# A change to a kernel

A Trainium2 kernel in raw Bass. Each change is traced through the code before it is run; then its result is given, and at the end why.

## The inputs

From the reference program:

~~~python
kernel_name = 'mk_conv_seq_d2_conv_nhwc64_0f0246'
~~~

The reference program's inputs, by name, type and shape:

~~~text
x: float32 [8, 256, 256, 64]
L0_conv_qkv_w: float32 [192, 64]
L0_conv_qkv_b: float32 [192]
L0_conv_proj_w: float32 [64, 64]
L0_conv_proj_b: float32 [64]
L0_conv_logit_scale: float32 [4, 1, 1]
L0_conv_cpb_w1: float32 [512, 2]
L0_conv_cpb_b1: float32 [512]
L0_conv_cpb_w2: float32 [4, 512]
L0_conv_norm1_g: float32 [64]
L0_conv_norm1_b: float32 [64]
L0_conv_norm2_g: float32 [64]
L0_conv_norm2_b: float32 [64]
L0_conv_fc1_w: float32 [256, 64]
L0_conv_fc1_b: float32 [256]
L0_conv_fc2_w: float32 [64, 256]
L0_conv_fc2_b: float32 [64]
L1_conv_w_real: float32 [64, 128, 128]
L1_conv_w_imag: float32 [64, 128, 128]
~~~

## The kernel

This version passes the check below. Parts that the changes do not touch are left out, as marked.

~~~python
from collections import namedtuple
from contextlib import ExitStack
import numpy as np
import concourse.bass as bass
from concourse import mybir
F32 = mybir.dt.float32
ALU = mybir.AluOpType
ACT = mybir.ActivationFunctionType
AX = mybir.AxisListType
P = 128
C = 64
HEADS, HD = 4, 16
WIN = 4
HID = 256
ROWS = 16
CPS = 8
# ... lines 17 to 22 stand in the diff
MODES = 128
T = 256
Group = namedtuple("Group", "s off")
def shape_constants():
    ax = np.arange(-(WIN - 1), WIN, dtype=np.float32)
# ... lines 28 to 49 left out
    amp = np.where(m == 0, 1.0, 2.0)[:, None] / T
    cr, ci = amp * np.cos(ang), -amp * np.sin(ang)
    dft = np.concatenate([fr, fi, -fi, fr], axis=1)
    inverse = np.concatenate([cr, ci], axis=1)
    average = np.concatenate([ma.T[:P], ma.T[P:]], axis=1)
# ... lines 55 to 61 stand in the diff
    NS = B * H // ROWS
    G = NS * GPS
    BL1, NCH = out.shape[0], C
    HALF = W // 2
    GC = HALF // GPS
    xr = x.rearrange("b h w c -> (b h) w c")
    yr = y.rearrange("b h c w -> (b h) c w")
    with ExitStack() as ctx:
        def sb(name, cols):
            return ctx.enter_context(nc.sbuf_tensor(name, [P, cols], F32))
        def sem(name):
            return ctx.enter_context(nc.semaphore(name))
        ps = ctx.enter_context(nc.psum_tensor("ps", [P, 8, 512], F32))
        arena = sb("arena", 2 * T * C)
        used = [0]
        def carve(cols):
            a = used[0]
            used[0] += cols
            assert used[0] <= 2 * T * C
            return arena[:, a:a + cols]
        ident = carve(P)
        wqkv = carve(2 * 3 * C).rearrange("p (a n) -> p a n", a=2)
        wproj = carve(C)
# ... lines 85 to 94 stand in the diff
        cb1 = carve(4)
        cw2 = carve(4 * HEADS).rearrange("p (k h) -> p k h", k=4)
        hid = carve(4 * RELS).rearrange("p (k r) -> p k r", k=4)
# ... lines 98 to 111 stand in the diff
        oT = carve(SLOTS * P).rearrange("p (s g n) -> p s g n", s=SLOTS, g=4)
        nd, nsq = [carve(SC) for _ in range(2)], [carve(SC) for _ in range(2)]
        lsum, lssq, lrt, lrs = ([carve(SLOTS) for _ in range(2)] for _ in range(4))
        x1 = [carve(SC) for _ in range(2)]
        x1o2 = [carve(SC) for _ in range(2)]
        x1T = carve(PAIRS * P)
        hT = carve(2 * 2 * 512).rearrange("p (a k n) -> p a k n", a=2, k=2)
        h2 = carve(SC)
        yo = carve(SC)
        ystripe = carve(ROWS * HALF).rearrange("p (r q n) -> p r q n", r=ROWS, q=GPS)
# ... lines 122 to 125 left out
        amat = [sb(f"amat{i}", 512) for i in range(NB)]
        xch = [sb(f"xch{i}", 512) for i in range(NB)]
        orow = arena[:, :].rearrange("p (k n c) -> p k n c", k=2, c=C)
        att = ps[:, 0:4, :]
        S = att[:, :, 0:256].rearrange("p h (s m) -> p h s m", m=32)
# ... lines 131 to 137 stand in the diff
        squared, summed = sem("squared"), sem("summed")
        rooted, factor = sem("rooted"), sem("factor")
        qk_norm, v_put, xo_put = sem("qk_norm"), sem("v_put"), sem("xo_put")
        qkT_ps, qkT_sb = sem("qkT_ps"), sem("qkT_sb")
        S_ps, biased, maxed, shifted = sem("S_ps"), sem("biased"), sem("maxed"), sem("shifted")
        exped, prob_sum, probs, probT_sb = sem("exped"), sem("prob_sum"), sem("probs"), sem("probT_sb")
        pv_ps, oT_sb, proj_ps = sem("pv_ps"), sem("oT_sb"), sem("proj_ps")
        ln1_d, ln1_sq, ln1_ss, ln1_rt, ln1_n = (sem(f"ln1_{n}") for n in ("d", "sq", "ss", "rt", "n"))
        ln2_d, ln2_sq, ln2_ss, ln2_rt, ln2_n = (sem(f"ln2_{n}") for n in ("d", "sq", "ss", "rt", "n"))
        x1_sb, x1T_ps, x1T_sb = sem("x1_sb"), sem("x1T_ps"), sem("x1T_sb")
        fc1_ps, gelued, fc2_ps = sem("fc1_ps"), sem("gelued"), sem("fc2_ps")
        y_sb, yT_ps, yT_sb, y_out = sem("y_sb"), sem("yT_ps"), sem("yT_sb"), sem("y_out")
        w_in = [sem("w_in0"), sem("w_in1")]
        v_ps, v_sb, m_ps, m_sb = sem("v_ps"), sem("v_sb"), sem("m_ps"), sem("m_sb")
        m_out = [sem(f"m_out{i}") for i in range(NB)]
        ch_in = [sem(f"ch_in{i}") for i in range(NB)]
        o_ps, o_act, o_dve, rows_out = sem("o_ps"), sem("o_act"), sem("o_dve"), sem("rows_out")
        def there(g):
            return not isinstance(g.s, int) or 0 <= g.s * GPS + g.off < G
        def need(eng, s, per, g, n):
            if there(g):
                eng.wait_ge(s, g.s * (GPS * per) + (g.off * per + n))
        def over_groups(eng, step):
            for k in range(GPS):
                step(0, k)
            if NS > 1:
# ... lines 164 to 178 stand in the diff
            n = [0]
# ... lines 180 to 186 stand in the diff
            for h in range(HEADS):
                const(wproj[32 * h:32 * h + HD, :], proj_wt[h * HD:h * HD + HD, :])
            const(wproj[HD:HD + 1, :], proj_b)
# ... lines 190 to 197 stand in the diff
            const(cw1[0:2, :], cpb_w1t)
            const(cco[0:2, :], coords)
            const(cb1, cpb_b1)
            const(cw2, cpb_w2t.rearrange("(k p) h -> p k h", k=4))
            const(dftm[:, :], dft)
# ... lines 203 to 205 left out
            def mix_loads(c2, j, first):
                if not first:
                    sp.wait_ge(v_ps, c2 * 2 + (j - 1))
                sp.dma_start(wri[j][:, 0:P], w_real[bass.ds(c2 * 2 + j, 1)].rearrange("a m k -> (a m) k")).then_inc(w_in[j], 16)
                sp.dma_start(wri[j][:, P:2 * P], w_imag[bass.ds(c2 * 2 + j, 1)].rearrange("a m k -> (a m) k")).then_inc(w_in[j], 16)
            def mix_store(c2, j):
                sp.wait_ge(m_sb, c2 * 2 + j + 1)
                sp.dma_start(mix[bass.ds(c2 * 2 + j, 1)].rearrange("a p n -> (a p) n"), amat[j][:, :]).then_inc(m_out[j], 16)
# ... lines 214 to 222 left out
            def load_x(g):
                par = g.off % 2
# ... lines 225 to 227 left out
                src = xr[bass.ds(g.s * ROWS, ROWS)] if g.off < GPS else xr[bass.ds((g.s + 1) * ROWS, ROWS)]
                for sl in range(SLOTS):
                    c0 = (sl % 2) * HALF + q * GC + (sl // 2) * CPS
                    sp.dma_start(xin[par][:, sl, :], src[:, c0:c0 + CPS, :]).then_inc(x_in[par], 16)
            def store_y(s):
                need(sp, yT_sb, 1, Group(s, GPS - 1), 1)
                for a in range(2):
                    sp.dma_start(
                        yr[bass.ds(s * ROWS, ROWS), :, a * HALF:(a + 1) * HALF].rearrange("r c n -> c r n"),
                        ystripe[a * C:(a + 1) * C].rearrange("p r q n -> p r (q n)")).then_inc(y_out, 16)
            load_x(Group(0, 0))
            load_x(Group(0, 1))
            def step(s, k):
# ... lines 241 to 247 stand in the diff
            if NS > 2:
                with sp.Fori(1, NS - 1) as s:
                    for k in range(GPS):
                        step(s, k)
# ... lines 252 to 259 stand in the diff
            def channel_in(b, cq, j, before):
                if before is not None:
                    sp.wait_ge(o_ps, before)
                c = cq * NB + j
                sp.dma_start(amat[j][:, :], mix[bass.ds(c, 1)].rearrange("a p n -> (a p) n")).then_inc(ch_in[j], 16)
# ... lines 265 to 272 left out
        @block.tensor
        def _(pe):
            mm = pe.matmul
            pe.wait_ge(consts, consts_in)
# ... lines 277 to 291 stand in the diff
                    pe.wait_ge(v_sb, c2 * 2 + (j - 1))
                mm(mmb[j], wri[j][:, 0:P], dftm[:, 0:512], start=True, stop=False)
                mm(mmb[j], wri[j][:, P:2 * P], dftm[:, 512:1024], start=False, stop=True).then_inc(v_ps, 1)
            def mix_step2(c2, j, first):
# ... lines 296 to 298 left out
                for k in range(2):
                    for r in range(2):
                        ins = mm(ps[:, j, k * T:(k + 1) * T], vri[j][:, r * T + k * P:r * T + (k + 1) * P],
                                 invm[:, r * T:(r + 1) * T], start=(r == 0), stop=(r == 1))
                ins.then_inc(m_ps, 1)
# ... lines 304 to 307 left out
            with pe.Fori(1, NCH // 2) as c2:
                for j in range(2):
                    mix_step(c2, j, False)
# ... lines 311 to 405 stand in the diff
                                     qkT[32 * h:32 * h + HD, sl, 0, 32 * g:32 * g + 32],
                                     qkT[32 * h:32 * h + HD, sl, 1, 32 * g:32 * g + 32],
# ... lines 408 to 426 stand in the diff
                if not first:
                    pe.wait_ge(o_dve if j % 2 else o_act, cq * 2 + (b * (NCH // 2) + j // 2 - 1))
                for k in range(2):
                    for r in range(2):
                        ins = mm(ps[:, j, k * T:(k + 1) * T], amat[j][:, r * T + k * P:r * T + (k + 1) * P],
                                 xch[j][:, r * T:(r + 1) * T], start=(r == 0), stop=(r == 1))
                ins.then_inc(o_ps, 1)
# ... lines 434 to 437 left out
                    for j in range(NB):
                        channel(b, cq, j, False)
        @block.scalar
# ... lines 441 to 449 stand in the diff
                if not first:
                    act.wait_ge(m_ps, c2 * 2 + (j - 1))
                f(vri[j][:, :], mmb[j], ACT.Copy).then_inc(v_sb, 1)
            for j in range(2):
                mix_step(0, j, True)
            with act.Fori(1, NCH // 2) as c2:
# ... lines 456 to 472 stand in the diff
                    f(pr, pr, ACT.Exp).then_inc(exped, 1)
# ... lines 474 to 515 stand in the diff
                f(orow[:, :, :, bass.ds(cq * NB + j, 1)].rearrange("p k n c -> p (k n) c"),
                  ps[:, j, :].unsqueeze(2), ACT.Copy).then_inc(o_act, 1)
            act.wait_ge(y_out, 32 * NS)
# ... lines 519 to 532 left out
        @block.vector
        def _(dve):
            tt, ts = dve.tensor_tensor, dve.tensor_scalar
# ... lines 536 to 542 stand in the diff
            dve.wait_ge(made, 4)
            for k in range(4):
# ... lines 545 to 558 stand in the diff
                    dve.wait_ge(m_out[j], c2 * 16)
                tt(amat[j][:, :], ps[:, j, :], avgm[:, :], ALU.add).then_inc(m_sb, 1)
            for j in range(2):
                mix_step(0, j, True)
            with dve.Fori(1, NCH // 2) as c2:
                for j in range(2):
# ... lines 565 to 608 stand in the diff
                    dve.reciprocal(rn, rt).then_inc(factor, 1)
# ... lines 610 to 639 stand in the diff
                dve.tensor_copy(orow[:, :, :, bass.ds(cq * NB + j, 1)].rearrange("p k n c -> p (k n) c"),
                                ps[:, j, :].unsqueeze(2)).then_inc(o_dve, 1)
            dve.wait_ge(y_out, 32 * NS)
# ... lines 643 to 649 left out
        def _(pool):
            tt = pool.tensor_tensor
            pool.memset(ident, 0.0).then_inc(made_id, 1)
            pool.wait_ge(made_id, 1)
            pool.affine_select(out=ident, in_=ident, compare_op=ALU.not_equal, fill=1.0, base=0,
                               pattern=[[-1, P]], channel_multiplier=1).then_inc(made_id, 1)
# ... lines 656 to 668 stand in the diff
                if there(i1):
                    need(pool, maxed, 1, i1, 1)
# ... lines 671 to 712 stand in the diff
         "fc1_wt": t("fc1_w"), "fc1_b": cols("fc1_b"), "fc2_wt": t("fc2_w"), "fc2_b": row("fc2_b"),
         "w_real": np.asarray(inputs[L1 + "w_real"]), "w_imag": np.asarray(inputs[L1 + "w_imag"])}
    a.update(shape_constants())
# ... lines 716 to 732 left out
~~~

## The check

Each version is built for the chip and then run in the instruction-level simulator with its race detector on. The run must end, and the outputs must be finite and agree with the reference within bounds. A version can fail by a data race, a semaphore race, a deadlock, NaN or inf, wrong values, a read of memory that it has not written, or a refusal by the build. The simulator fills memory that was never written with NaN and refuses most reads of bytes that still belong to an earlier tile.

## Change 1, to the kernel above

~~~diff
--- before.py
+++ after.py
@@ -17,6 +17,7 @@
 SLOTS = 8
 PAIRS = SLOTS // 2
 GPS = 4
+LAG = 4
 OFF = -30000.0
 RELS = (2 * WIN - 1) ** 2
 KERNEL = 25
@@ -55,7 +56,7 @@
     return {"coords": coords, "pick": pick.reshape(RELS + 1, 32 * P),
             "dft": dft.astype(np.float32), "inverse": inverse.astype(np.float32),
             "average": average.astype(np.float32)}
-def swin_then_fourier(nc, x, qkv_wt, qkv_b, proj_wt, proj_b, logit_scale, cpb_w1t, cpb_b1, cpb_w2t,
+def swin_then_fourier(nc, x, qkv_wt, qkv_b, v_b, proj_wt, proj_b, logit_scale, cpb_w1t, cpb_b1, cpb_w2t,
                       n1g, n1b, n2g, n2b, fc1_wt, fc1_b, fc2_wt, fc2_b, w_real, w_imag,
                       coords, pick, dft, inverse, average, out, y, mix):
     B, H, W, _ = x.shape
@@ -85,10 +86,11 @@
         w1 = carve(2 * HID).rearrange("p (a n) -> p a n", a=2)
         b1 = carve(2)
         w2 = carve(2 * C).rearrange("p (k n) -> p k n", k=2)
-        bqkv = carve(3 * C)
+        bqk = carve(2 * C)
+        bvcol, pickb, wproj2 = carve(1), carve(P), carve(C)
         g1, o1, g2, o2, b2 = (carve(C) for _ in range(5))
         scale = carve(HEADS)
-        eps = carve(1)
+        eps, warm = carve(1), carve(1)
         relb = carve(HEADS * 32).rearrange("p (h m) -> p h m", h=HEADS)
         picks = carve(32 * P).rearrange("p (m q) -> p m q", m=32)
         cw1, cco = carve(512), carve(RELS)
@@ -98,14 +100,15 @@
         table = carve(HEADS)
         SC = SLOTS * C
         xin = [carve(SC).rearrange("p (s c) -> p s c", s=SLOTS) for _ in range(2)]
-        xo1 = [carve(SC) for _ in range(2)]
+        xo1 = [carve(SC) for _ in range(4)]
         xT = [carve(PAIRS * P).rearrange("p (s n) -> p s n", s=PAIRS) for _ in range(2)]
-        qkv = carve(SLOTS * 3 * C).rearrange("p (s n) -> p s n", s=SLOTS)
+        qk = carve(SLOTS * 2 * C).rearrange("p (s n) -> p s n", s=SLOTS)
         sq = carve(SLOTS * 2 * C)
         ss, rt, rn = (carve(SLOTS * 2 * HEADS) for _ in range(3))
         qkn = carve(SLOTS * 2 * P).rearrange("p (s k h d) -> p s k h d", s=SLOTS, k=2, h=HEADS)
         qkT = carve(SLOTS * 2 * P).rearrange("p (s k n) -> p s k n", s=SLOTS, k=2)
-        vpad = [carve(SLOTS * P).rearrange("p (s h d) -> p s h d", s=SLOTS, h=HEADS) for _ in range(2)]
+        vpad = [sb(f"vpad{i}", SLOTS * P)[:, :].rearrange("p (s h d) -> p s h d", s=SLOTS, h=HEADS)
+                for i in range(4)]
         prob = carve(HEADS * SLOTS * 32).rearrange("p (h s m) -> p h s m", h=HEADS, s=SLOTS)
         mx, sm, rs = (carve(HEADS * SLOTS) for _ in range(3))
         probT = carve(HEADS * SLOTS * 32).rearrange("p (h s n) -> p h s n", h=HEADS, s=SLOTS)
@@ -131,7 +134,8 @@
         PV = att[:, :, 256:512].rearrange("p g (s n) -> p g s n", n=32)
         mmb = [ps[:, 4, :], ps[:, 5, :]]
         acc, tr = ps[:, 6, :], ps[:, 7, :]
-        consts, made, set_up, made_id = sem("consts"), sem("made"), sem("set_up"), sem("made_id")
+        consts, made, set_up = sem("consts"), sem("made"), sem("set_up")
+        made_id, pick_made = sem("made_id"), sem("pick_made")
         x_in = [sem("x_in0"), sem("x_in1")]
         xT_ps, xT_sb = sem("xT_ps"), sem("xT_sb")
         qkv_ps, qkv_sb = sem("qkv_ps"), sem("qkv_sb")
@@ -164,15 +168,16 @@
                 with eng.Fori(1, NS) as s:
                     for k in range(GPS):
                         step(s, k)
-            for k in range(2):
+            for k in range(LAG):
                 step(NS, k)
+        last = Group(NS - 1, GPS - 1)
         def row(t):
             return t.unsqueeze(1).to_broadcast([P, SLOTS, C])
         def slots(t):
             return t.rearrange("p (s c) -> p s c", s=SLOTS)
         def per_slot(t):
             return t.unsqueeze(2).to_broadcast([P, SLOTS, C])
-        consts_in = 16 * 27
+        consts_in = 16 * 30
         block = ctx.enter_context(nc.Block())
         @block.sync
         def _(sp):
@@ -180,7 +185,7 @@
             def const(dst, src):
                 n[0] += 1
                 sp.dma_start(dst, src).then_inc(consts, 16)
-            sp.wait_ge(set_up, 6)
+            sp.wait_ge(set_up, 7)
             for a in range(2):
                 const(wqkv[a * C:a * C + C, a, :], qkv_wt)
                 const(w1[a * C:a * C + C, a, :], fc1_wt)
@@ -190,8 +195,9 @@
             const(b1, fc1_b)
             const(w2, fc2_wt.rearrange("(k p) n -> p k n", k=2))
             const(scale, logit_scale.partition_broadcast(P))
-            const(bqkv[:, 0:C], qkv_b[0, 0:C].partition_broadcast(P))
-            const(bqkv[:, 2 * C:3 * C], qkv_b[0, 2 * C:3 * C].partition_broadcast(P))
+            const(bqk[:, 0:C], qkv_b[0, 0:C].partition_broadcast(P))
+            for h in range(HEADS):
+                const(bvcol[32 * h:32 * h + HD, :], v_b[h * HD:h * HD + HD, :])
             for dst, src in ((g1, n1g), (o1, n1b), (g2, n2g), (o2, n2b), (b2, fc2_b)):
                 const(dst, src[0, :].partition_broadcast(P))
             const(picks[0:RELS + 1], pick.rearrange("r (m q) -> r m q", m=32))
@@ -241,7 +247,7 @@
                 if k < 2 or not isinstance(s, int) or s < NS - 1:
                     if there(Group(s, k + 2)):
                         load_x(Group(s, k + 2))
-                if k == 1 and not (isinstance(s, int) and s == 0):
+                if k == GPS - 1 and not (isinstance(s, int) and s == 0):
                     store_y(s - 1)
             for k in range(GPS):
                 step(0, k)
@@ -252,8 +258,8 @@
             if NS > 1:
                 for k in range(GPS):
                     step(NS - 1, k)
-            step(NS, 0)
-            step(NS, 1)
+            for k in range(LAG):
+                step(NS, k)
             sp.wait_ge(y_out, 32 * NS)
             for j in range(2):
                 sp.wait_ge(m_out[j], 16 * (NCH // 2))
@@ -277,15 +283,17 @@
             for k in range(4):
                 mm(acc[:, k * RELS:(k + 1) * RELS], cw1[0:2, k * P:(k + 1) * P], cco[0:2, :],
                    start=True, stop=True).then_inc(made, 1)
-            pe.wait_ge(set_up, 7)
+            pe.wait_ge(set_up, 8)
             for k in range(4):
                 ins = mm(tr[0:RELS, 0:HEADS], hid[:, k, :], cw2[:, k, :], start=(k == 0), stop=(k == 3))
             ins.then_inc(made, 1)
-            pe.wait_ge(set_up, 9)
+            pe.wait_ge(set_up, 10)
             for m in range(32):
                 ins = mm(acc.rearrange("p (m h) -> p m h", h=HEADS)[:, m, :], picks[0:RELS + 1, m, :],
                          table[0:RELS + 1, :], start=True, stop=True)
             ins.then_inc(made, 1)
+            pe.wait_ge(made_id, 12)
+            mm(tr[:, 0:C], pickb, wproj, start=True, stop=True).then_inc(made, 1)
             def mix_step(c2, j, first):
                 pe.wait_ge(w_in[j], c2 * 32 + 32)
                 if not first:
@@ -311,95 +319,21 @@
                 for j in range(2):
                     mix_step2(c2, j, False)
             pe.wait_ge(m_sb, NCH)
-            pe.wait_ge(set_up, 10)
-            pe.wait_ge(made_id, 7)
+            pe.wait_ge(set_up, 14)
+            pe.wait_ge(made_id, 11)
             def step(s, k):
-                i0, i1, i2 = Group(s, k), Group(s, k - 1), Group(s, k - 2)
+                i0, i1, i2, i3, i4, i5 = (Group(s, k - d) for d in range(6))
                 par = k % 2
-                if there(i0):
-                    pe.wait_ge(x_in[par], s * (2 * SLOTS * 16) + (k // 2 + 1) * SLOTS * 16)
-                    need(pe, x1T_sb, 1, i1._replace(off=k - 2), 1)
-                    for p in range(PAIRS):
-                        ins = pe.transpose(tr[:, p * P:(p + 1) * P],
-                                           xin[par][:, 2 * p:2 * p + 2, :].rearrange("p s c -> p (s c)"), ident)
-                    ins.then_inc(xT_ps, 1)
-                if there(i2):
-                    need(pe, x1T_sb, 1, i2, 1)
-                    for j in range(4):
-                        if j < 2:
-                            need(pe, qkT_sb, 4, i1, 3 + j)
-                        else:
-                            need(pe, gelued, 4, i2, j - 1)
-                        mm(mmb[j % 2], w1[:, j // 2, (j % 2) * P:(j % 2 + 1) * P], x1T,
-                           start=True, stop=True).then_inc(fc1_ps, 1)
-                if there(i0):
-                    need(pe, xT_sb, 1, i0, 1)
-                    for p in range(PAIRS):
-                        if p < 2:
-                            need(pe, gelued, 4, i2, 3 + p)
-                            if not there(i2):
-                                need(pe, qkT_sb, 4, i1, 3 + p)
-                        else:
-                            need(pe, qkv_sb, 4, i0, p - 1)
-                        mm(mmb[p % 2][:, 0:6 * C], xT[par][:, p, :], wqkv.rearrange("p a n -> p (a n)"),
-                           start=True, stop=True).then_inc(qkv_ps, 1)
-                if there(i2):
-                    need(pe, gelued, 4, i2, 4)
-                    for sl in range(SLOTS):
-                        for kk in range(2):
-                            ins = mm(acc[:, sl * C:(sl + 1) * C],
-                                     hT[:, sl % 2, kk, (sl // 2) * P:(sl // 2 + 1) * P], w2[:, kk, :],
-                                     start=(kk == 0), stop=(kk == 1))
-                    ins.then_inc(fc2_ps, 1)
-                if there(i1):
-                    pe.wait_ge(made_id, 7)
-                    need(pe, probT_sb, 1, i1, 1)
-                    need(pe, v_put, 1, i1, 1)
-                    need(pe, oT_sb, 1, i2, 1)
-                    vp = vpad[(k - 1) % 2]
-                    for sl in range(SLOTS):
-                        for g in range(4):
-                            for h in range(HEADS):
-                                ins = mm(PV[32 * h:32 * h + 32, g, sl, :], vp[32 * g:32 * g + 32, sl, h, :],
-                                         probT[32 * g:32 * g + 32, h, sl, :], start=True, stop=True,
-                                         tile_position=(32 * g, 32 * h))
-                    ins.then_inc(pv_ps, 1)
-                def qk_transposed(f):
-                    if f < 2:
-                        need(pe, qk_norm, 1, i0, 1)
-                        need(pe, qkv_sb, 4, i0, 3 + f)
-                    else:
-                        need(pe, qkT_sb, 4, i0, f - 1)
-                    for j in range(4):
-                        ins = pe.transpose(mmb[f % 2][:, j * P:(j + 1) * P],
-                                           qkn[:, 2 * f + j // 2, j % 2, :, :].rearrange("p h d -> p (h d)"), ident)
-                    ins.then_inc(qkT_ps, 1)
-                if there(i0):
-                    qk_transposed(0)
-                    qk_transposed(1)
-                if there(i1):
-                    need(pe, oT_sb, 1, i1, 1)
-                    need(pe, ln2_d, 3, i2, 1)
-                    for sl in range(SLOTS):
-                        ins = mm(acc[:, sl * C:(sl + 1) * C], oT[:, sl, :, :].rearrange("p g n -> p (g n)"), wproj,
-                                 start=True, stop=True)
-                    ins.then_inc(proj_ps, 1)
-                if there(i0):
-                    qk_transposed(2)
-                    qk_transposed(3)
-                if there(i2):
-                    need(pe, y_sb, 2, i2, 2)
-                    need(pe, xT_sb, 1, i0, 1)
-                    if not there(i0):
-                        need(pe, x1T_sb, 1, i2, 1)
-                    for p in range(PAIRS):
-                        ins = pe.transpose(tr[:, p * P:(p + 1) * P], yo[:, p * P:(p + 1) * P], ident)
-                    ins.then_inc(yT_ps, 1)
+                def turn(dst, tiles, done):
+                    for j, t in enumerate(tiles):
+                        ins = pe.transpose(dst[:, j * P:(j + 1) * P], t, ident)
+                    ins.then_inc(done, 1)
                 def scores(sl):
-                    pe.wait_ge(made_id, 7)
-                    need(pe, qkT_sb, 4, i0, sl // 2 + 1)
+                    pe.wait_ge(made_id, 11)
                     if sl == 0:
-                        need(pe, biased, 1, i1, 1)
+                        need(pe, oT_sb, 1, i3, 1)
+                    if sl % 2 == 0:
+                        need(pe, qkT_sb, 4, i1, sl // 2 + 1)
                     for h in range(HEADS):
                         for g in range(4):
                             ins = mm(S[32 * g:32 * g + 32, h, sl, :],
@@ -408,19 +342,105 @@
                                      start=True, stop=True, tile_position=(32 * h, 32 * g))
                     if sl == SLOTS - 1:
                         ins.then_inc(S_ps, 1)
-                if there(i0):
-                    for sl in range(SLOTS - 2):
+                def weighted(sl):
+                    if sl == 0:
+                        pe.wait_ge(made_id, 11)
+                        need(pe, probT_sb, 1, i2, 1)
+                        need(pe, v_put, 4, i2, 4)
+                        need(pe, biased, 1, i1, 1)
+                    for g in range(4):
+                        for h in range(HEADS):
+                            ins = mm(PV[32 * h:32 * h + 32, g, sl, :], vpad[(k - 2) % 4][32 * g:32 * g + 32, sl, h, :],
+                                     probT[32 * g:32 * g + 32, h, sl, :], start=True, stop=True,
+                                     tile_position=(32 * g, 32 * h))
+                    if sl == SLOTS - 1:
+                        ins.then_inc(pv_ps, 1)
+                def qk_turned(f):
+                    if f == 0:
+                        need(pe, qk_norm, 1, i0, 1)
+                    if f < 2:
+                        need(pe, gelued, 4, i3, 3 + f)
+                        if not there(i3):
+                            need(pe, v_put, 4, i0, 3 + f)
+                    else:
+                        need(pe, qkT_sb, 4, i0, f - 1)
+                    turn(mmb[f % 2], [qkn[:, 2 * f + j // 2, j % 2, :, :].rearrange("p h d -> p (h d)")
+                                      for j in range(4)], qkT_ps)
+                for sl in range(SLOTS):
+                    if there(i1):
                         scores(sl)
-                if there(i1):
-                    need(pe, x1_sb, 3, i1, 2)
-                    need(pe, yT_sb, 1, i2, 1)
+                    if sl == 3 and there(i0):
+                        pe.wait_ge(x_in[par], s * (2 * SLOTS * 16) + (k // 2 + 1) * SLOTS * 16)
+                        need(pe, yT_sb, 1, i5, 1)
+                        if not there(i5):
+                            need(pe, x1T_sb, 1, i4, 1)
+                            need(pe, xT_sb, 1, i1, 1)
+                        turn(tr, [xin[par][:, 2 * p:2 * p + 2, :].rearrange("p s c -> p (s c)")
+                                  for p in range(PAIRS)], xT_ps)
+                if there(i4):
+                    need(pe, gelued, 4, i4, 4)
+                    need(pe, ln1_d, 2, i3, 2)
+                    if not there(i3):
+                        need(pe, ln2_d, 3, i5, 1)
+                    for sl in range(SLOTS):
+                        for kk in range(2):
+                            ins = mm(acc[:, sl * C:(sl + 1) * C],
+                                     hT[:, sl % 2, kk, (sl // 2) * P:(sl // 2 + 1) * P], w2[:, kk, :],
+                                     start=(kk == 0), stop=(kk == 1))
+                    ins.then_inc(fc2_ps, 1)
+                if there(i0):
                     need(pe, xT_sb, 1, i0, 1)
                     for p in range(PAIRS):
-                        ins = pe.transpose(tr[:, p * P:(p + 1) * P], x1[(k - 1) % 2][:, p * P:(p + 1) * P], ident)
-                    ins.then_inc(x1T_ps, 1)
-                if there(i0):
-                    for sl in range(SLOTS - 2, SLOTS):
-                        scores(sl)
+                        if p < 2:
+                            need(pe, qkT_sb, 4, i1, 3 + p)
+                        else:
+                            need(pe, v_put, 4, i0, p - 1)
+                        mm(mmb[p % 2][:, 0:6 * C], xT[par][:, p, :], wqkv.rearrange("p a n -> p (a n)"),
+                           start=True, stop=True).then_inc(qkv_ps, 1)
+                for sl in range(SLOTS):
+                    if there(i2):
+                        weighted(sl)
+                    if sl == 1 and there(i3):
+                        need(pe, x1_sb, 3, i3, 2)
+                        need(pe, xT_sb, 1, i0, 1)
+                        if not there(i0):
+                            need(pe, yT_sb, 1, i5, 1)
+                            need(pe, xT_sb, 1, last, 1)
+                        turn(tr, [x1[(k - 3) % 2][:, p * P:(p + 1) * P] for p in range(PAIRS)], x1T_ps)
+                if there(i3):
+                    need(pe, x1T_sb, 1, i3, 1)
+                    for j in range(4):
+                        if j < 2:
+                            need(pe, v_put, 4, i0, 3 + j)
+                            if not there(i0):
+                                need(pe, qkT_sb, 4, last, 3 + j)
+                                need(pe, gelued, 4, i4, 3 + j)
+                        else:
+                            need(pe, gelued, 4, i3, j - 1)
+                        mm(mmb[j % 2], w1[:, j // 2, (j % 2) * P:(j % 2 + 1) * P], x1T,
+                           start=True, stop=True).then_inc(fc1_ps, 1)
+                if there(i4):
+                    need(pe, y_sb, 2, i4, 2)
+                    need(pe, x1T_sb, 1, i3, 1)
+                    if not there(i3):
+                        need(pe, yT_sb, 1, i5, 1)
+                    turn(tr, [yo[:, p * P:(p + 1) * P] for p in range(PAIRS)], yT_ps)
+                for sl in range(SLOTS):
+                    if there(i2):
+                        if sl == 0:
+                            need(pe, oT_sb, 1, i2, 1)
+                            need(pe, ln2_d, 3, i4, 1)
+                            if not there(i4):
+                                need(pe, ln1_d, 2, i3, 2)
+                        ins = mm(acc[:, sl * C:(sl + 1) * C], oT[:, sl, :, :].rearrange("p g n -> p (g n)"),
+                                 wproj2, start=True, stop=True)
+                        if sl == SLOTS - 1:
+                            ins.then_inc(proj_ps, 1)
+                    if there(i0):
+                        if sl in (3, 4):
+                            qk_turned(sl - 3)
+                        if sl in (6, 7):
+                            qk_turned(sl - 4)
             over_groups(pe, step)
             def channel(b, cq, j, first):
                 pe.wait_ge(ch_in[j], cq * 32 + (b * (NCH // NB) + 1) * 32)
@@ -441,9 +461,9 @@
         def _(act):
             f = act.activation
             act.wait_ge(consts, consts_in)
-            act.wait_ge(set_up, 8)
+            act.wait_ge(set_up, 9)
             f(table[0:RELS, :], table[0:RELS, :], ACT.Sigmoid).then_inc(set_up, 1)
-            act.wait_ge(set_up, 11)
+            act.wait_ge(set_up, 12)
             f(scale, scale, ACT.Exp).then_inc(set_up, 1)
             def mix_step(c2, j, first):
                 act.wait_ge(v_ps, c2 * 2 + j + 1)
@@ -456,17 +476,25 @@
                 for j in range(2):
                     mix_step(c2, j, False)
             def step(s, k):
-                i0, i1, i2 = Group(s, k), Group(s, k - 1), Group(s, k - 2)
+                i0, i1, i2, i3, i4, i5 = (Group(s, k - d) for d in range(6))
                 par = k % 2
+                def norm_square(g, kk, d, sqd, ssd, last, prev):
+                    need(act, d, last, g, last)
+                    need(act, ssd, 1, prev, 1)
+                    f(nsq[kk], nd[kk], ACT.Square).then_inc(sqd, 1)
+                def norm_root(g, kk, ssd, rtd, nn, prev):
+                    need(act, ssd, 1, g, 1)
+                    need(act, nn, 2, prev, 2)
+                    f(lrt[kk], lssq[kk], ACT.Sqrt, scale=1.0 / C, bias=eps).then_inc(rtd, 1)
+                def qk_out(j):
+                    need(act, qkT_ps, 4, i0, j + 1)
+                    if j == 0:
+                        need(act, S_ps, 1, i1, 1)
+                    f(qkT[:, 2 * j:2 * j + 2, :, :].rearrange("p s k n -> p (s k n)"), mmb[j % 2],
+                      ACT.Copy).then_inc(qkT_sb, 1)
                 if there(i0):
                     need(act, xT_ps, 1, i0, 1)
                     f(xT[par].rearrange("p s n -> p (s n)"), tr, ACT.Copy).then_inc(xT_sb, 1)
-                if there(i2):
-                    for j in range(4):
-                        need(act, fc1_ps, 4, i2, j + 1)
-                        if j == 0:
-                            need(act, fc2_ps, 1, i2._replace(off=k - 3), 1)
-                        f(hT[:, j // 2, j % 2, :], mmb[j % 2], ACT.Gelu, bias=b1[:, j % 2:j % 2 + 1]).then_inc(gelued, 1)
                 if there(i1):
                     need(act, shifted, 1, i1, 1)
                     pr = prob.rearrange("p h s m -> p (h s m)")
@@ -474,42 +502,33 @@
                 if there(i0):
                     need(act, qkv_sb, 4, i0, 4)
                     need(act, summed, 2, i1, 1)
-                    f(sq.rearrange("p (s n) -> p s n", s=SLOTS), qkv[:, :, 0:2 * C], ACT.Square).then_inc(squared, 1)
+                    f(sq, qk.rearrange("p s n -> p (s n)"), ACT.Square).then_inc(squared, 1)
+                if there(i4):
+                    norm_square(i4, 1, ln2_d, ln2_sq, ln2_ss, 3, i5)
+                if there(i0):
                     need(act, summed, 2, i0, 2)
                     need(act, factor, 2, i1, 1)
                     f(rt, ss, ACT.Sqrt).then_inc(rooted, 1)
-                def norm_root(g, kk, d, sqd, ssd, rtd, nn, last, prev):
-                    need(act, d, last, g, last)
-                    need(act, ssd, 1, prev, 1)
-                    f(nsq[kk], nd[kk], ACT.Square).then_inc(sqd, 1)
-                    need(act, ssd, 1, g, 1)
-                    need(act, nn, 2, prev, 1)
-                    f(lrt[kk], lssq[kk], ACT.Sqrt, scale=1.0 / C, bias=eps).then_inc(rtd, 1)
+                if there(i4):
+                    norm_root(i4, 1, ln2_ss, ln2_rt, ln2_n, i5)
+                if there(i3):
+                    f(warm, eps, ACT.Gelu)
                 if there(i2):
-                    norm_root(i2, 1, ln2_d, ln2_sq, ln2_ss, ln2_rt, ln2_n, 3, Group(s, k - 3))
-                if there(i1):
-                    need(act, pv_ps, 1, i1, 1)
-                    need(act, proj_ps, 1, i2, 1)
+                    need(act, pv_ps, 1, i2, 1)
+                    need(act, proj_ps, 1, i3, 1)
                     f(oT.rearrange("p s g n -> p g s n"), PV, ACT.Copy).then_inc(oT_sb, 1)
-                if there(i0):
+                if there(i3):
                     for j in range(4):
-                        need(act, qkT_ps, 4, i0, j + 1)
+                        need(act, fc1_ps, 4, i3, j + 1)
                         if j == 0:
-                            need(act, S_ps, 1, i1, 1)
-                        f(qkT[:, 2 * j:2 * j + 2, :, :].rearrange("p s k n -> p (s k n)"), mmb[j % 2],
-                          ACT.Copy).then_inc(qkT_sb, 1)
-                if there(i1):
-                    norm_root(i1, 0, ln1_d, ln1_sq, ln1_ss, ln1_rt, ln1_n, 2, Group(s, k - 2))
+                            need(act, fc2_ps, 1, i4, 1)
+                        f(hT[:, j // 2, j % 2, :], mmb[j % 2], ACT.Gelu, bias=b1[:, j % 2:j % 2 + 1]).then_inc(gelued, 1)
+                if there(i0):
+                    for j in range(4):
+                        qk_out(j)
                 if there(i2):
-                    need(act, yT_ps, 1, i2, 1)
-                    q = (k - 2) % GPS
-                    if q == 0 and not (isinstance(s, int) and s == 0):
-                        act.wait_ge(y_out, s * 32)
-                    f(ystripe[:, :, q, :].rearrange("p r (i j) -> p i r j", j=CPS),
-                      tr.rearrange("p (i r j) -> p i r j", i=PAIRS, j=CPS), ACT.Copy).then_inc(yT_sb, 1)
-                if there(i1):
-                    need(act, x1T_ps, 1, i1, 1)
-                    f(x1T, tr, ACT.Copy).then_inc(x1T_sb, 1)
+                    norm_square(i2, 0, ln1_d, ln1_sq, ln1_ss, 2, i3)
+                    norm_root(i2, 0, ln1_ss, ln1_rt, ln1_n, i3)
             over_groups(act, step)
             def put(b, cq, j):
                 act.wait_ge(o_ps, cq * NB + (b * NCH + j + 1))
@@ -536,7 +555,8 @@
             dve.memset(wqkv, 0.0).then_inc(set_up, 1)
             dve.memset(wproj, 0.0).then_inc(set_up, 1)
             dve.memset(w1, 0.0).then_inc(set_up, 1)
-            dve.memset(bqkv, 0.0).then_inc(set_up, 1)
+            dve.memset(bqk, 0.0).then_inc(set_up, 1)
+            dve.memset(bvcol, 0.0).then_inc(set_up, 1)
             dve.memset(table, OFF / 16).then_inc(set_up, 1)
             dve.memset(eps, 1e-5).then_inc(set_up, 1)
             dve.wait_ge(consts, consts_in)
@@ -545,14 +565,16 @@
                 ins = ts(hid[:, k, :], acc[:, k * RELS:(k + 1) * RELS], cb1[:, k:k + 1], 0.0, ALU.add, ALU.max)
             ins.then_inc(set_up, 1)
             dve.wait_ge(made, 5)
-            dve.wait_ge(set_up, 7)
+            dve.wait_ge(set_up, 8)
             dve.tensor_copy(table[0:RELS, :], tr[0:RELS, 0:HEADS]).then_inc(set_up, 1)
             dve.wait_ge(made, 6)
             ts(relb.rearrange("p h m -> p m h"), acc[:, 0:P].rearrange("p (m h) -> p m h", h=HEADS),
                16.0, None, ALU.mult).then_inc(set_up, 1)
-            dve.wait_ge(set_up, 10)
+            dve.wait_ge(set_up, 11)
             ts(scale, scale, float(np.float32(np.log(100.0))), None, ALU.min).then_inc(set_up, 1)
-            dve.wait_ge(set_up, 12)
+            dve.wait_ge(set_up, 13)
+            dve.wait_ge(made, 7)
+            dve.tensor_copy(wproj2, tr[:, 0:C]).then_inc(set_up, 1)
             def mix_step(c2, j, first):
                 dve.wait_ge(m_ps, c2 * 2 + j + 1)
                 if not first:
@@ -565,44 +587,64 @@
                     mix_step(c2, j, False)
             pr3 = prob.rearrange("p h s m -> p (h s) m")
             def step(s, k):
-                i0, i1, i2, i3 = (Group(s, k - d) for d in range(4))
-                def qkv_bias(p):
-                    need(dve, qkv_ps, 4, i0, p + 1)
-                    if p == 0:
-                        need(dve, qk_norm, 1, i1, 1)
-                        need(dve, v_put, 1, i1, 1)
-                        need(dve, squared, 1, i1, 1)
-                    tt(qkv[:, 2 * p:2 * p + 2, :], mmb[p % 2][:, 0:6 * C].rearrange("p (s n) -> p s n", s=2),
-                       bqkv.unsqueeze(1).to_broadcast([P, 2, 3 * C]), ALU.add).then_inc(qkv_sb, 1)
+                i0, i1, i2, i3, i4, i5 = (Group(s, k - d) for d in range(6))
+                def norm_sums(src, g, kk, d, n0, last):
+                    dve.tensor_reduce(lsum[kk], slots(src), AX.X, ALU.add).then_inc(d, 1)
+                    need(dve, d, last, g, n0 + 1)
+                    dve.scalar_tensor_tensor(slots(nd[kk]), per_slot(lsum[kk]), 1.0 / C, slots(src),
+                                             ALU.mult, ALU.subtract).then_inc(d, 1)
+                def norm_scale(g, kk, sqd, ssd, rtd, nn):
+                    need(dve, sqd, 1, g, 1)
+                    dve.tensor_reduce(lssq[kk], slots(nsq[kk]), AX.X, ALU.add).then_inc(ssd, 1)
+                    need(dve, rtd, 1, g, 1)
+                    dve.reciprocal(lrs[kk], lrt[kk]).then_inc(nn, 1)
+                    need(dve, nn, 2, g, 1)
+                    tt(slots(nd[kk]), slots(nd[kk]), per_slot(lrs[kk]), ALU.mult).then_inc(nn, 1)
                 if there(i1):
                     need(dve, S_ps, 1, i1, 1)
                     need(dve, probT_sb, 1, i2, 1)
                     tt(prob, S, relb.unsqueeze(2).to_broadcast([P, HEADS, SLOTS, 32]), ALU.add).then_inc(biased, 1)
+                if there(i1):
                     need(dve, biased, 1, i1, 1)
                     need(dve, shifted, 1, i2, 1)
                     dve.tensor_reduce(mx, pr3, AX.X, ALU.max).then_inc(maxed, 1)
-                if there(i0):
-                    qkv_bias(0)
-                    qkv_bias(1)
+                if there(i4):
+                    need(dve, fc2_ps, 1, i4, 1)
+                    tt(slots(h2), slots(acc), row(b2), ALU.add).then_inc(ln2_d, 1)
+                if there(i0):
+                    for p in range(PAIRS):
+                        need(dve, qkv_ps, 4, i0, p + 1)
+                        if p == 0:
+                            need(dve, qk_norm, 1, i1, 1)
+                            need(dve, squared, 1, i1, 1)
+                            need(dve, pv_ps, 1, i4, 1)
+                        tt(qk[:, 2 * p:2 * p + 2, :],
+                           mmb[p % 2][:, 0:6 * C].rearrange("p (s n) -> p s n", s=2)[:, :, 0:2 * C],
+                           bqk.unsqueeze(1).to_broadcast([P, 2, 2 * C]), ALU.add).then_inc(qkv_sb, 1)
+                        dve.tensor_copy(vpad[k][:, 2 * p:2 * p + 2, :, 0:HD],
+                                        mmb[p % 2][:, 0:6 * C].rearrange("p (s n) -> p s n", s=2)[:, :, 2 * C:3 * C]
+                                        .rearrange("p s (h d) -> p s h d", h=HEADS)).then_inc(v_put, 1)
+                if there(i4):
+                    need(dve, ln2_d, 3, i4, 1)
+                    need(dve, y_sb, 2, i5, 2)
+                    norm_sums(h2, i4, 1, ln2_d, 1, 3)
+                if there(i0):
+                    need(dve, squared, 1, i0, 1)
+                    need(dve, rooted, 1, i1, 1)
+                    dve.tensor_reduce(ss, sq.rearrange("p (n d) -> p n d", d=HD), AX.X, ALU.add).then_inc(summed, 1)
+                    need(dve, summed, 2, i0, 1)
+                    ts(ss, ss, 1e-24, None, ALU.max).then_inc(summed, 1)
+                if there(i3):
+                    need(dve, x1T_ps, 1, i3, 1)
+                    dve.tensor_copy(x1T, tr).then_inc(x1T_sb, 1)
                 if there(i1):
                     need(dve, exped, 1, i1, 1)
                     dve.tensor_reduce(sm, pr3, AX.X, ALU.add).then_inc(prob_sum, 1)
                     need(dve, prob_sum, 2, i1, 1)
                     need(dve, probs, 1, i2, 1)
                     dve.reciprocal(rs, sm).then_inc(prob_sum, 1)
-                if there(i0):
-                    qkv_bias(2)
-                    qkv_bias(3)
-                    need(dve, squared, 1, i0, 1)
-                    need(dve, rooted, 1, i1, 1)
-                    dve.tensor_reduce(ss, sq.rearrange("p (n d) -> p n d", d=HD), AX.X, ALU.add).then_inc(summed, 1)
-                    need(dve, summed, 2, i0, 1)
-                    ts(ss, ss, 1e-24, None, ALU.max).then_inc(summed, 1)
-                if there(i1):
-                    need(dve, probs, 1, i1, 1)
-                    need(dve, pv_ps, 1, i2, 1)
-                    dve.transpose(probT.rearrange("p h s n -> p (h s n)"),
-                                  prob.rearrange("p h s m -> p (h s m)")).then_inc(probT_sb, 1)
+                if there(i4):
+                    norm_scale(i4, 1, ln2_sq, ln2_ss, ln2_rt, ln2_n)
                 if there(i0):
                     need(dve, rooted, 1, i0, 1)
                     need(dve, qk_norm, 1, i1, 1)
@@ -610,30 +652,23 @@
                     need(dve, factor, 2, i0, 1)
                     rq = rn.rearrange("p (s k h) -> p s k h", s=SLOTS, k=2)[:, :, 0, :]
                     tt(rq, rq, scale.unsqueeze(1).to_broadcast([P, SLOTS, HEADS]), ALU.mult).then_inc(factor, 1)
-                def norm_sums(src, g, kk, d, n0, last, sq_prev, prev):
-                    dve.tensor_reduce(lsum[kk], slots(src), AX.X, ALU.add).then_inc(d, 1)
-                    need(dve, d, last, g, n0 + 1)
-                    dve.scalar_tensor_tensor(slots(nd[kk]), per_slot(lsum[kk]), 1.0 / C, slots(src),
-                                             ALU.mult, ALU.subtract).then_inc(d, 1)
-                def norm_scale(g, kk, sqd, ssd, rtd, nn, prev):
-                    need(dve, sqd, 1, g, 1)
-                    dve.tensor_reduce(lssq[kk], slots(nsq[kk]), AX.X, ALU.add).then_inc(ssd, 1)
-                    need(dve, rtd, 1, g, 1)
-                    dve.reciprocal(lrs[kk], lrt[kk]).then_inc(nn, 1)
-                    need(dve, nn, 2, g, 1)
-                    tt(slots(nd[kk]), slots(nd[kk]), per_slot(lrs[kk]), ALU.mult).then_inc(nn, 1)
+                if there(i1):
+                    need(dve, probs, 1, i1, 1)
+                    need(dve, pv_ps, 1, i2, 1)
+                    dve.transpose(probT.rearrange("p h s n -> p (h s n)"),
+                                  prob.rearrange("p h s m -> p (h s m)")).then_inc(probT_sb, 1)
+                if there(i4):
+                    need(dve, yT_ps, 1, i4, 1)
+                    if k == 0 and not (isinstance(s, int) and s < 2):
+                        dve.wait_ge(y_out, s * 32 - 32)
+                    dve.tensor_copy(ystripe[:, :, k, :].rearrange("p r (i j) -> p i r j", j=CPS),
+                                    tr.rearrange("p (i r j) -> p i r j", i=PAIRS, j=CPS)).then_inc(yT_sb, 1)
                 if there(i2):
-                    need(dve, fc2_ps, 1, i2, 1)
-                    tt(slots(h2), slots(acc), row(b2), ALU.add).then_inc(ln2_d, 1)
-                    need(dve, ln2_d, 3, i2, 1)
-                    need(dve, y_sb, 2, i3, 2)
-                    norm_sums(h2, i2, 1, ln2_d, 1, 3, None, None)
-                    norm_scale(i2, 1, ln2_sq, ln2_ss, ln2_rt, ln2_n, i3)
-                if there(i1):
-                    need(dve, proj_ps, 1, i1, 1)
-                    need(dve, x1_sb, 3, i2, 2)
-                    norm_sums(acc, i1, 0, ln1_d, 0, 2, None, None)
-                    norm_scale(i1, 0, ln1_sq, ln1_ss, ln1_rt, ln1_n, i2)
+                    need(dve, proj_ps, 1, i2, 1)
+                    need(dve, x1_sb, 3, i3, 2)
+                    norm_sums(acc, i2, 0, ln1_d, 0, 2)
+                if there(i2):
+                    norm_scale(i2, 0, ln1_sq, ln1_ss, ln1_rt, ln1_n)
             over_groups(dve, step)
             def put(b, cq, j):
                 dve.wait_ge(o_ps, cq * NB + (b * NCH + j + 1))
@@ -656,13 +691,16 @@
             pool.memset(qkn, 0.0).then_inc(made_id, 1)
             for v in vpad:
                 pool.memset(v, 0.0).then_inc(made_id, 1)
-            pool.wait_ge(made_id, 5)
+            pool.wait_ge(made_id, 7)
             for v in vpad:
                 pool.memset(v[:, :, :, HD:HD + 1], 1.0).then_inc(made_id, 1)
-            pool.wait_ge(made_id, 7)
+            pool.wait_ge(made_id, 11)
             pool.wait_ge(consts, consts_in)
+            pool.tensor_copy(pickb, ident).then_inc(pick_made, 1)
+            pool.wait_ge(pick_made, 1)
+            tt(pickb[:, HD:HD + 1], pickb[:, HD:HD + 1], bvcol, ALU.add).then_inc(made_id, 1)
             def step(s, k):
-                i0, i1, i2, i3 = (Group(s, k - d) for d in range(4))
+                i0, i1, i2, i3, i4, i5 = (Group(s, k - d) for d in range(6))
                 par = k % 2
                 hs = HEADS * SLOTS
                 pr3 = prob.rearrange("p h s m -> p (h s) m")
@@ -671,42 +709,38 @@
                     tt(pr3, pr3, mx.unsqueeze(2).to_broadcast([P, hs, 32]), ALU.subtract).then_inc(shifted, 1)
                 if there(i0):
                     pool.wait_ge(x_in[par], s * (2 * SLOTS * 16) + (k // 2 + 1) * SLOTS * 16)
-                    tt(slots(xo1[par]), xin[par], row(o1), ALU.add).then_inc(xo_put, 1)
+                    tt(slots(xo1[k]), xin[par], row(o1), ALU.add).then_inc(xo_put, 1)
                 if there(i1):
                     need(pool, prob_sum, 2, i1, 2)
                     tt(pr3, pr3, rs.unsqueeze(2).to_broadcast([P, hs, 32]), ALU.mult).then_inc(probs, 1)
+                if there(i4):
+                    need(pool, ln2_n, 2, i4, 2)
+                    need(pool, yT_ps, 1, Group(s, k - 5), 1)
+                    tt(slots(nd[1]), slots(nd[1]), row(g2), ALU.mult).then_inc(y_sb, 1)
+                    need(pool, y_sb, 2, i4, 1)
+                    tt(yo, x1o2[k % 2], nd[1], ALU.subtract).then_inc(y_sb, 1)
                 if there(i0):
                     need(pool, factor, 2, i0, 2)
                     need(pool, qkT_ps, 4, i1, 4)
-                    need(pool, pv_ps, 1, i2, 1)
                     tt(qkn.rearrange("p s k h d -> p (s k h) d")[:, :, 0:HD],
-                       qkv[:, :, 0:2 * C].rearrange("p s (n d) -> p s n d", d=HD),
+                       qk.rearrange("p s (n d) -> p (s n) d", d=HD),
                        rn.unsqueeze(2).to_broadcast([P, SLOTS * 2 * HEADS, HD]), ALU.mult).then_inc(qk_norm, 1)
-                    pool.tensor_copy(vpad[par][:, :, :, 0:HD],
-                                     qkv[:, :, 2 * C:3 * C].rearrange("p s (h d) -> p s h d", d=HD)).then_inc(v_put, 1)
                 if there(i2):
-                    kk = (k - 2) % 2
-                    need(pool, ln2_n, 2, i2, 2)
-                    need(pool, yT_ps, 1, i3, 1)
-                    tt(slots(nd[1]), slots(nd[1]), row(g2), ALU.mult).then_inc(y_sb, 1)
-                    need(pool, y_sb, 2, i2, 1)
-                    tt(yo, x1o2[kk], nd[1], ALU.subtract).then_inc(y_sb, 1)
-                if there(i1):
-                    kk = (k - 1) % 2
-                    need(pool, ln1_n, 2, i1, 2)
-                    need(pool, x1T_ps, 1, i3, 1)
+                    need(pool, ln1_n, 2, i2, 2)
+                    need(pool, x1T_ps, 1, i4, 1)
                     tt(slots(nd[0]), slots(nd[0]), row(g1), ALU.mult).then_inc(x1_sb, 1)
-                    need(pool, x1_sb, 3, i1, 1)
-                    tt(x1[kk], xo1[kk], nd[0], ALU.subtract).then_inc(x1_sb, 1)
-                    need(pool, x1_sb, 3, i1, 2)
-                    tt(slots(x1o2[kk]), slots(x1[kk]), row(o2), ALU.add).then_inc(x1_sb, 1)
+                    need(pool, x1_sb, 3, i2, 1)
+                    tt(x1[k % 2], xo1[(k - 2) % 4], nd[0], ALU.subtract).then_inc(x1_sb, 1)
+                    need(pool, x1_sb, 3, i2, 2)
+                    tt(slots(x1o2[k % 2]), slots(x1[k % 2]), row(o2), ALU.add).then_inc(x1_sb, 1)
             over_groups(pool, step)
 def arrays_of(inputs):
     L0, L1 = "L0_conv_", "L1_conv_"
     t = lambda n: np.ascontiguousarray(np.asarray(inputs[L0 + n]).T)
     row = lambda n: np.asarray(inputs[L0 + n]).reshape(1, -1)
     cols = lambda n: np.ascontiguousarray(np.asarray(inputs[L0 + n]).reshape(-1, P).T)
-    a = {"x": np.asarray(inputs["x"]), "qkv_wt": t("qkv_w"), "qkv_b": row("qkv_b"), "proj_wt": t("proj_w"),
+    a = {"x": np.asarray(inputs["x"]), "qkv_wt": t("qkv_w"), "qkv_b": row("qkv_b"),
+         "v_b": np.asarray(inputs[L0 + "qkv_b"])[2 * C:].reshape(-1, 1), "proj_wt": t("proj_w"),
          "proj_b": row("proj_b"), "logit_scale": np.asarray(inputs[L0 + "logit_scale"]).reshape(-1),
          "cpb_w1t": t("cpb_w1"), "cpb_b1": cols("cpb_b1"), "cpb_w2t": t("cpb_w2"),
          "n1g": row("norm1_g"), "n1b": row("norm1_b"), "n2g": row("norm2_g"), "n2b": row("norm2_b"),
~~~

### Trace

1. Hunks in order.
 - Adds `LAG = 4` and the `v_b` argument.
 - `bqkv` becomes `bqk` (2C), with new `bvcol`, `pickb`, `wproj2`, `warm`.
 - `xo1` goes to 4 buffers, `qkv` becomes `qk`, and `vpad` moves out of the arena and goes to four buffers.
 - Adds the `pick_made` semaphore; the tail is LAG steps; adds `last`; `consts_in` is 16*30.
 - SP: set_up wait 7, `bvcol` loads, `store_y` at k == 3.
 - PE: setup counts, a fold matmul into `tr`, a rewritten step.
 - ACT, DVE and Pool steps are reordered to lags 0 to 4. The V copy, x1T copy and ystripe copy move to DVE.
 - `arrays_of` gains `v_b`.

2. Constants. Two bqkv loads leave; one bqk and four bvcol loads come: 27 - 2 + 5 = 30, as written. The K half of `bqk` stays at memset 0, as before.

3. `set_up`. Seven DVE memsets give 7, hid 8, table 9, Sigmoid 10, relb 11, min 12, Exp 13, wproj2 14. The waits are SP 7, PE 8, DVE 8, ACT 9, PE 10, DVE 11, ACT 12, DVE 13, PE 14. Each names its producer, and a chain orders them. `made` runs 4, 5, 6, 7.

4. `made_id`: 2 for ident, 3 for qkn, 4 to 7 for vpad, 8 to 11 for the ones, 12 for pickb. `pool.wait_ge(made_id, 7)` and PE's 11 and 12 fit. pickb's in-place add follows `pick_made`, and bvcol follows consts. The fold matmul overwrites `tr` after PE saw set_up 10, later than the table copy (9).

5. Is the V bias folded correctly? `pickb` is identity plus bvcol in column 16, so row 16 of pickb.T @ wproj is proj_b plus v_b through the projection. Row 16 of oT is the sum of probabilities, 1. The other rows equal wproj, and rows 48, 80, 112 are zero. Values agree.

6. Space. Inside the arena xo1 adds 1024 columns, qk saves 512 and vpad saves 2048. The small buffers add about 130, so it shrinks. Outside, 4 x 4 KiB is added. Arena 128, vpad 16 and the 512-column buffers leave tens of KiB below about 208, though lines 122 to 125 are not shown.

7. `tr` (bank 7) is written per step as x(i0), x1(i3), y(i4). x waits yT_sb(i5), x1 waits xT_sb(i0), y waits x1T_sb(i3). In the loop at s=1, k=0, `there(i5)` is true although i5 is group -1: the wait is 4-5+1 = 0, and the x1T_sb fallback is skipped. Is group 0's x1T still being read? PE at step (0,3) waited `need(pe, x1T_sb, 1, i3, 1)` before fc1, and xT_sb of group 3 before qkv. That closes it. In the tail, (NS,0) uses yT_sb(i5) and xT_sb(last); (NS,3) y uses yT_sb(i5).

8. Other waits at s=1, k=0 that come to 0: with i5, ln2_n gives 8-10+2 = 0, ln2_ss 0, y_sb 0 and Pool's yT_ps 0; and y_out 32-32 = 0. None is negative, and all describe "nothing earlier".

9. `acc` (bank 6): fc2(i4) waits ln1_d(i3) 2, after both DVE reads of the previous projection; proj(i2) waits ln2_d(i4) 1, the h2 read. Without i4, ln1_d(i3) is used; at (NS,3) without i3, ln2_d(i5). Nothing open.

10. `mmb` (banks 4, 5): qkv p<2 waits qkT_sb(i1) 3, 4; p>=2 waits v_put(i0) 1, 2. fc1 waits v_put 3, 4, and DVE issues the Q/K add before each V copy. qk_turned waits gelued(i3) 3, 4, or v_put without i3. The tail fc1 waits qkT_sb(last) and gelued(i4).

11. Banks 0 to 3. Scores(i1) wait oT_sb(i3). weighted(i2) waits biased(i1), so DVE's read of S has ended before PV is written. Does scores of group 1 at step (0,2) overtake biased(0)? No weighted ran at (0,1), but qkv there waited v_put of group 1, which DVE does after biased(0). With i1 absent in the tail, the earlier projection had already waited oT_sb. Row tile h keeps to bank h for S and row tile g to bank g for PV, so two row tiles never share a bank.

12. SBUF reuse. `vpad[k]` is written after pv_ps(i4) and read as `(k-2)%4` after v_put(i2) 4. DVE's first write follows qkv_ps, and PE waited made_id 12 before it, so the Pool memsets are done. `xo1[k]` is read two steps later, on Pool. `x1[k%2]` waits x1T_ps(i4). `x1o2[k%2]` is read for i4 before the i2 write, which waits on Pool's own later x1_sb 2. The new x1T copy on DVE follows x1T_ps(i3), hence fc1(i4), since matmuls complete in program order (the Trainium skill's tensor engine page). `qk` waits qk_norm and squared of i1. `yo` waits yT_ps(i5).

13. Cycle over a step? PE scores, x and fc2 need only earlier steps. ACT copies xT; PE does qkv with DVE; Pool shifts, ACT exps. ACT squares i0 and i4. DVE sums i0, then needs x1T_ps, which needs only previous-step x1_sb, probT_sb and this step's biased. DVE then does prob sums and ln2_ss; ACT's ln2 root and oT follow. fc1 and Gelu alternate. Pool's y needs ln2_n, and qkn needs factor. yT follows, then projection with qk_turned: f=2 needs qkT_sb 1, which ACT gives after Gelu. DVE's ln1 needs proj_ps, ACT's ln1 comes last. No back edge appears.

14. Store: group (s-1,3) is copied at step (s,3), where SP calls `store_y(s-1)`; its loads for the next steps are already issued. DVE waits y_out s*32-32 before rewriting the stripe at step s, the stores up to s-2. At (NS,3) the last store goes out. The body of load_x's waits is not shown.

15. `warm` is written by ACT without a semaphore and lies inside `orow`. A later gelued increment on strict-FIFO ACT precedes DVE's y_out wait. The reshaped `qk` view merges 8 x 16 contiguous columns; the new DVE copies keep three free dims and 4-byte data. GpSimd touches no PSUM.

16. No fault was found. The riskiest access is the x transpose into `tr` at s=1, k=0, closed by `need(pe, x1T_sb, 1, i3, 1)` of step (0,3). The remaining doubt is the zero-valued waits and unshown load waits. The forecast is a pass.

Verdict before the run: it passes the check (chance of passing: 87 in 100).

### Result

The version passed the check.

## Why change 1 passed

A near version failed with a data race:

~~~text
PsumBankConflict: PSUM bank conflict (core 0): DVE READ(ps) and the earlier Activation READ(ps) both use PSUM bank 4, partitions 0-31, and nothing orders them: the earlier instruction is Activation instruction #89 and engine DVE is only synchronized with Activation instructions through #87.
Prior Instruction I-4802 : ACT Activation wait:S[qkT_ps]>=11 out=[dt.float32@arena_set+16278:[[32768, 128], [1, 512]]] in=[dt.float32@ps_set+2048:[[4096, 128], [1, 512]], 0, 1, 0] func=ActivationFunctionType.Copy  update:S[qkT_sb]++1
[cut]
~~~

From that version to this one:

~~~diff
--- before.py
+++ after.py
@@ -485,5 +485,5 @@
                 def norm_root(g, kk, ssd, rtd, nn, prev):
                     need(act, ssd, 1, g, 1)
-                    need(act, nn, 2, prev, 1)
+                    need(act, nn, 2, prev, 2)
                     f(lrt[kk], lssq[kk], ACT.Sqrt, scale=1.0 / C, bias=eps).then_inc(rtd, 1)
                 def qk_out(j):
@@ -667,5 +667,5 @@
                     need(dve, proj_ps, 1, i2, 1)
                     need(dve, x1_sb, 3, i3, 2)
-                    norm_sums(mmb[0], i2, 0, ln1_d, 0, 2)
+                    norm_sums(acc, i2, 0, ln1_d, 0, 2)
                 if there(i2):
                     norm_scale(i2, 0, ln1_sq, ln1_ss, ln1_rt, ln1_n)
~~~

The place that could most easily have broken is the layer-norm sum in DVE's step: `norm_sums(acc, i2, 0, ln1_d, 0, 2)`. The projection is written into `acc`, bank 6. In the printed step code only PE writes that bank and only DVE reads it. `need(dve, proj_ps, 1, i2, 1)` orders the read after the projection. PE's waits on `ln1_d` and `ln2_d` hold back the next fc2 and projection.

The near version had `norm_sums(mmb[0], ...)`, which is bank 4. The other line that differs, the count in `need(act, nn, 2, prev, 2)`, makes ACT wait for one more DVE instruction of the previous group; it does not order DVE's read behind ACT's copy. ACT copies qkT out of that bank. The ACT instruction named waits `qkT_ps>=11`. That is 4*2+3, the third copy (j=2) of group 2, in the step where DVE norms group 0.

DVE's wait on `proj_ps` carries no order with that copy. Before the increment PE had waited for only the first qkT copy, in `qk_turned(2)`. The wait of `qk_turned(3)` comes after it. This fits "synchronized with Activation instructions through #87": likely j=0 is #87 and j=2 is #89.

The rule is in the message and in the Trainium skill's PSUM page: two engines may not touch one bank and quadrant unordered, reads included. By the code, `mmb[0]` does not hold the projection either; a value failure there is not run.

On a chip. No chip run of this version is shown, and a pass in the simulator leaves that open.

The trace in hindsight. Step 9 decided it: it follows `acc` through its fc2 and projection writes and its DVE reads. It names bank 6 but does not state that ACT stays off that bank; the near version moved DVE's read to bank 4, which ACT reads.

Step 13 is false in "needs only previous-step x1_sb, probT_sb and this step's biased". The x1 transpose also waits for this step's `xT_sb`, and stands behind qkv, which needs `v_put` 1 and 2 of `i0`. No cycle follows.

Step 15 is false in "merges 8 x 16 contiguous columns". The view merges 8 slots by 8 runs (Q and K, 4 heads each) into 64 runs of 16.

Steps 6 and 14 rested partly on left-out lines. The pass settles their doubts, and that of the zero-valued waits, for the simulator.

To carry over. When a reordered step moves a reader of PSUM, list for its bank every engine that reads or writes it, and check that the reader's wait covers the last access of each, reads by another engine included.
